# A change to a kernel

A Trainium2 kernel in raw Bass. Each change is traced through the code before it is run; then its result is given, and at the end why.

## The inputs

From the reference program:

~~~python
kernel_name = 'mk_gps_d1_gnn_r8_2c2934'
~~~

The reference program's inputs, by name, type and shape:

~~~text
x: float32 [1250, 1024]
src: int32 [40000]
dst: int32 [40000]
edge_type_8: int32 [40000]
L0_gnn_weight: float32 [8, 1024, 1024]
L0_gnn_root: float32 [1024, 1024]
L0_gnn_bias: float32 [1024]
L0_gnn_w_gate: float32 [2048, 1024]
L0_gnn_b_gate: float32 [1024]
L0_mix_Wq: float32 [1024, 1024]
L0_mix_Wk: float32 [1024, 1024]
L0_mix_Wv: float32 [1024, 1024]
L0_mix_Wg: float32 [1024, 1024]
L0_mix_bg: float32 [1024]
L0_mix_Wo: float32 [1024, 1024]
L0_ffn_W_f: float32 [1024, 2048]
L0_ffn_b_f: float32 [1024]
L0_ffn_W_i: float32 [1024, 2048]
L0_ffn_b_i: float32 [1024]
L0_ffn_W_o: float32 [1024, 2048]
L0_ffn_b_o: float32 [1024]
L0_ffn_W_c: float32 [1024, 2048]
L0_ffn_b_c: float32 [1024]
~~~

## The kernel

This version passes the check below. Parts that the changes do not touch are left out, as marked.

~~~python
from contextlib import ExitStack
import concourse.bass as bass
from concourse import mybir
F32 = mybir.dt.float32
F32R = mybir.dt.float32r
BF16 = mybir.dt.bfloat16
I16 = mybir.dt.int16
I32 = mybir.dt.int32
ALU = mybir.AluOpType
ACT = mybir.ActivationFunctionType
AX = mybir.AxisListType
N = 1250
D = 1024
E = 40000
R = 8
T = 10
P = N // T
K = D // 128
H = 512
HEAD = 64
PAIRS = D // (2 * HEAD)
EC = E // P
B = R * T
CAP = 5
SLOTS = CAP * 128
MAX_ROUNDS = -(-E // SLOTS)
SORTED = E + (MAX_ROUNDS + 1) * SLOTS
KEY = 128
NO_ROW = 4096
# ... lines 30 to 35 stand in the diff
INPUT_, CELL_, OUTPUT_ = range(3)
# ... lines 37 to 42 stand in the diff
    def __init__(self, sem):
        self.sem, self.n = sem, 0
    def inc(self, instruction):
        self.n += 1
        instruction.then_inc(self.sem, 1)
# ... lines 48 to 52 left out
def build(nc, x, src, dst, edge_type, weight, root, bias, w_gate, b_gate, Wq, Wk, Wv, Wg, bg, Wo,
          W_i, b_i, W_o, b_o, W_c, b_c, out):
    with ExitStack() as ctx:
        def sem(name):
            return ctx.enter_context(nc.semaphore(name))
# ... lines 58 to 62 left out
        ur_d = dram("ur_d", [N, D])
        zx_d = dram("zx_d", [N, D])
        acc_d = dram("acc_d", [N, D])
# ... lines 66 to 68 left out
        sorted_d = dram("sorted_d", [SORTED, 2], I32)
        def rows(t):
            return slice(t * P, (t + 1) * P)
# ... lines 72 to 74 left out
        def put(name, shape, dt=F32):
            size = {F32: 4, F32R: 4, I32: 4, BF16: 2}[dt]
            for n in shape[1:]:
                size *= n
            a = at(top[0], name, shape, dt)
            top[0] += up(size)
            return a
        ident = put("ident", [128, 128])
        iota = put("iota", [128, P])
        meta = put("meta", [128, B + 8], I32)
        inv = put("inv", [128, B])
        ksum = put("ksum", [128, PAIRS, 2])
# ... lines 87 to 92 stand in the diff
        pay = put("pay", [128, EC, 2], I32)
        pos = put("pos", [128, EC], I32)
        Whi = put("Whi", [128, K, D], F32R)
        Wlo = put("Wlo", [128, K, D], F32R)
        Wraw = put("Wraw", [128, K, D])
        free = top[0]
        aThi = put("aThi", [128, T, K, P], F32R)
        aTlo = put("aTlo", [128, T, K, P], F32R)
        io_at = top[0]
        io = put("io", [128, 2, D])
        res = put("res", [128, 2, D])
        small_at = top[0]
        kv = at(small_at, "kv", [128, PAIRS, 128])
# ... lines 106 to 108 left out
        bucket = put("bucket", [128, EC])
        node = put("node", [128, EC])
        cum = put("cum", [128, B + 1])
        per = put("per", [128, B])
        off = put("off", [128, B])
# ... lines 114 to 117 left out
        sel = at(pay_at + EC * 8, "sel", [128, EC])
        oh_node = at(step_at, "oh_node", [128, CB, P], BF16)
# ... lines 120 to 141 stand in the diff
        th = at(c_at + 2 * up(8 * K * P) + 24 * D, "th", [128, 2, D])
        zb = at(c_at + 2 * up(8 * K * P) + 32 * D, "zb", [128, 2, D])
        x1s = at(small_at, "x1s", [128, 2, D])
        ones = at(io_at, "ones", [128, P])
        before = at(io_at + 512, "before", [128, P])
        place = at(io_at + 1024, "place", [128, 2, EC])
        nobody = at(io_at + 1024 + 8 * EC, "nobody", [128, 2 * (SORTED - E) // 128], I32)
        acc = ctx.enter_context(nc.psum_tensor("acc", [128, 2, 2, H], F32))
# ... lines 150 to 155 stand in the diff
        w_hi, w_lo = sem("w_hi"), sem("w_lo")
        kstep = sem("kstep")
        x_in = [sem(f"x_in{i}") for i in range(2)]
        ln_done, xn_st = sem("ln_done"), [sem(f"xn_st{i}") for i in range(2)]
        turned, at_hi, at_lo = sem("turned"), sem("at_hi"), sem("at_lo")
        bias_in = sem("bias_in")
        evac = sem("evac")
        sig = sem("sig")
        res_st = [sem(f"res_st{i}") for i in range(2)]
        acc_st = [sem(f"acc_st{i}") for i in range(2)]
        neg, expd = sem("neg"), sem("expd")
        kv_done, kv_sb = sem("kv_done"), sem("kv_sb")
        q_turned, q_T, num_done, num_out, o_turned, ot_hi, ot_lo = (
# ... lines 169 to 175 stand in the diff
            sem(n) for n in ("cnt_oh", "cnt_mm", "inv_done", "meta_done"))
        pay_in, tables, tables_free = sem("pay_in"), sem("tables"), sem("tables_free")
        a_done, u_in = sem("a_done"), sem("u_in")
        idx_ready, oh_ready = sem("idx_ready"), sem("oh_ready")
        raw_in = [sem(f"raw_in{c}") for c in range(CAP)]
        g_zero, g_hi, g_lo, agg = sem("g_zero"), sem("g_hi"), sem("g_lo"), sem("agg")
        mean_out, m_turned, mt_hi, mt_lo, acc_free = (
            sem(n) for n in ("mean_out", "m_turned", "mt_hi", "mt_lo", "acc_free"))
        kv_zero, sort_const, keybase_done, table_step = (
            sem(n) for n in ("kv_zero", "sort_const", "keybase_done", "table_step"))
# ... lines 186 to 198 left out
        A_TILES = STAGES_A * T
        weights_a = [Wv, Wg, root, w_gate[D:2 * D, :], Wk, Wq, Wo]
# ... lines 201 to 204 left out
        LO_CREDIT, AGG_CREDIT, ACC_CREDIT = CAP, 2, 2
        block = ctx.enter_context(nc.Block())
        @block.sync
        def _(sp):
            def load_w(stage, source):
                for k in range(K):
                    if stage:
                        sp.wait_ge(w_lo, K * (stage - 1) + k + 1)
                    sp.dma_start(Wraw[:, k, :], source[k * 128:(k + 1) * 128, :]).then_inc(w_raw[k], 16)
            io_in = [Tally(x_in[0]), Tally(x_in[1])]
            res_out = [Tally(res_st[0]), Tally(res_st[1])]
            def load_io(t, source):
                io_in[t % 2].dma(sp.dma_start(io[0:P, t % 2, :], source[rows(t), :]))
# ... lines 218 to 237 stand in the diff
                    load_bias(biases_a[s])
                if s == K_:
# ... lines 240 to 245 left out
                if s == O_:
# ... lines 247 to 256 stand in the diff
                        sp.dma_start(xn_d[rows(t), :], io[0:P, t % 2, :]).then_inc(xn_st[t % 2], 16)
# ... lines 258 to 273 left out
                    if s == O_ and t >= 1 and t + 1 < T:
                        sp.wait_ge(evac, s * T + t)
                        load_io(t + 1, x)
                if s == STORED - 1:
                    for i in range(2):
                        res_out[i].wait(sp)
# ... lines 280 to 299 stand in the diff
            def load_lstm_w(s, source):
# ... lines 301 to 360 left out
        def _(pe):
# ... lines 362 to 369 left out
            def turn(source):
                for k in range(K):
                    tr = nc.tensor.transpose(tp[:, k // 4, (k % 4) * P:(k % 4 + 1) * P],
                                             source[:, k * 128:(k + 1) * 128], ident[0:P, 0:P])
                return tr
            def turn_x(t):
                pe.wait_ge(ln_done, t + 1)
                if t:
                    pe.wait_ge(at_lo, t)
                turn(io[0:P, t % 2, :]).then_inc(turned, 1)
# ... lines 380 to 387 stand in the diff
                                     io[0:P, t % 2, cols], start=(t == 0 and h % 4 == 0), stop=(t == T - 1),
                                     skip_group_check=True)
                    mm = nc.tensor.matmul(aux[:, 0, 2 * h:2 * h + 2], res[0:P, t % 2, cols], ones2[0:P, :],
                                          start=(t == 0 and h == 0), stop=(t == T - 1), skip_group_check=True)
                mm.then_inc(kv_done, 1)
# ... lines 393 to 413 left out
            def sort_sums():
                pe.wait_ge(sort_cum, 1)
                pe.wait_ge(sort_const, 3)
                nc.tensor.matmul(aux[0:P, 1, 0:B], ones[0:P, :], per[0:P, :], start=True, stop=True)
                nc.tensor.matmul(aux[0:P, 1, 128:128 + B], before[0:P, :], per[0:P, :],
                                 start=True, stop=True).then_inc(sort_sum, 1)
# ... lines 420 to 438 stand in the diff
                    turn_o(n - 2)
                if s >= Q_ and 1 <= n < T + 1 and k == 3:
# ... lines 441 to 446 stand in the diff
                    pe.wait_ge(num_out, T - 1 + t)
                elif s == Q_ and t >= 2:
                    pe.wait_ge(num_out, t - 1)
                elif q >= 2:
                    pe.wait_ge(evac, q - 1)
                if s == V_:
                    pe.wait_ge(at_lo, t + 1)
                if s == O_:
                    pe.wait_ge(ot_lo, t + 1)
                for k in range(K):
                    beside(s, t, k)
# ... lines 458 to 504 stand in the diff
                with pe.Fori(0, R - 1) as r:
                    with pe.Fori(0, T // 2) as tt:
# ... lines 507 to 573 left out
        def _(act):
            def split_w(stage, k, raw_count, free_count, raw=w_raw, free=kstep, done=w_hi):
                act.wait_ge(raw[k], raw_count)
                if free_count is not None:
                    act.wait_ge(free, free_count)
                nc.scalar.copy(Whi[:, k, :], Wraw[:, k, :]).then_inc(done, 1)
            def split_w_a(s):
                for k in range(K):
                    split_w(s, k, 16 * (s + 1), s * T * K - K + k + 1 if s else None)
            def at_tile(t):
                act.wait_ge(turned, t + 1)
                nc.scalar.copy(as_blocks(aThi[:, t, :, :]), tpv).then_inc(at_hi, 1)
            def turned_q(t):
                act.wait_ge(q_turned, t + 1)
                if t:
                    act.wait_ge(num_done, t)
                else:
                    act.wait_ge(kv_sb, KV_COPIES)
                nc.scalar.copy(as_blocks(qT[:, :, :]), tpv).then_inc(q_T, 1)
# ... lines 593 to 633 stand in the diff
                    split_w(stage, k, (stage + 1) * 16, stage * (T * K) + (k + 1 - K))
            def round_start(i, stage):
                split_relation(stage, range(K))
                for c in range(CAP):
                    hi_part(i, 0, c)
                hi_part(i + 1, 1, 0)
                means(i, 0)
                hi_part(i + 1, 1, 1)
                turned_means(i, 0)
# ... lines 643 to 662 left out
            def relation_work(i, b, stage, first=False, last=False):
                bucket_work(i, 0, b, None if first else (stage, range(4, K)))
                bucket_work(i + 1, 1, b + 1)
                with act.Fori(1, T // 2 - 1) as tt:
                    bucket_work(i + tt * 2, 0, b + tt * 2)
                    bucket_work(i + tt * 2 + 1, 1, b + tt * 2 + 1)
# ... lines 669 to 680 stand in the diff
                relation_work(i0, 0, stage0, first=True)
# ... lines 682 to 723 left out
        def _(dve):
            step = Tally(dve_step)
            def chain(instruction):
                step.inc(instruction)
                step.wait(dve)
            def split_w(k, count, hi=w_hi, done=w_lo):
                dve.wait_ge(hi, count)
                nc.vector.tensor_tensor(Wlo[:, k, :], Wraw[:, k, :], Whi[:, k, :].bitcast(F32),
                                        ALU.subtract).then_inc(done, 1)
# ... lines 733 to 749 left out
            def ln_x(t):
                dve.wait_ge(x_in[t % 2], io_count(V_, t))
                layer_norm(io[0:P, t % 2, :]).then_inc(ln_done, 1)
            def lo_of_turned(out_hi, out_lo, hi, count, done):
                dve.wait_ge(hi, count)
                nc.vector.tensor_tensor(as_blocks(out_lo), tpv, as_blocks(out_hi).bitcast(F32),
                                        ALU.subtract).then_inc(done, 1)
# ... lines 757 to 772 left out
            def sort_bucket(b):
                chain(nc.vector.tensor_scalar(onehot_b[0:P, :], bucket[0:P, :], float(b), None, ALU.is_equal))
                chain(nc.vector.tensor_tensor_scan(scan[0:P, b % 2, :], onehot_b[0:P, :], onehot_b[0:P, :],
                                                   cum[0:P, b:b + 1], ALU.add, ALU.bypass))
                step.inc(nc.vector.copy_predicated(sel[0:P, :], onehot_b[0:P, :].bitcast(I16), scan[0:P, b % 2, :]))
                chain(nc.vector.tensor_copy(cum[0:P, b + 1:b + 2], scan[0:P, b % 2, EC - 1:EC]))
            def sort_offsets():
# ... lines 780 to 784 left out
                nc.vector.tensor_tensor(off[0:P, :], off[0:P, :], cum[0:P, 0:B], ALU.subtract).then_inc(sort_off, 1)
                nc.vector.tensor_copy(meta[0:P, 0:B], base[0:P, :]).then_inc(meta_done, 1)
                chain(nc.vector.tensor_reduce(stats[0:P, 15:16], total, AX.X, ALU.max))
                chain(nc.vector.tensor_scalar(stats[0:P, 15:16], stats[0:P, 15:16], float(SLOTS - 1),
# ... lines 789 to 794 stand in the diff
                for out_oh, value, width in ((oh_node, node, P), (oh_bucket, bucket, B)):
                    nc.vector.tensor_tensor(
                        out_oh[0:P, :, :], value[0:P, n * CB:(n + 1) * CB].unsqueeze(2).to_broadcast([P, CB, width]),
# ... lines 798 to 804 stand in the diff
                return acc[0:P, slot, :, :].rearrange("p h n -> p (h n)")
            def elu_plus_one(s, t):
                n = (s - K_) * T + t
                dve.wait_ge(kstep, K * (s * T + t + 1))
                nc.vector.tensor_scalar(res[0:P, t % 2, :], product(t % 2), 0.0, None, ALU.min).then_inc(neg, 1)
# ... lines 810 to 812 left out
            def kv_to_sbuf():
                dve.wait_ge(kv_done, T)
                both = tp[:, :, :].rearrange("p h (b n) -> p (h b) n", n=128)
                for h in range(2):
                    part, cols = slice(h * HEAD, (h + 1) * HEAD), slice(h * HEAD, (h + 1) * HEAD)
                    nc.vector.tensor_copy(kv[part, :, cols], both[part, :, cols]).then_inc(kv_sb, 1)
                    nc.vector.tensor_copy(ksum[part, :, h], aux[part, 0, h:2 * PAIRS:2]).then_inc(kv_sb, 1)
# ... lines 820 to 849 left out
            def finish_tile(s, t):
# ... lines 851 to 857 left out
                elif s == O_:
                    dve.wait_ge(x_in[t % 2], io_count(O_, t))
                    nc.vector.tensor_tensor(res[0:P, t % 2, :], product(t % 2), io[0:P, t % 2, :],
                                            ALU.add).then_inc(evac, 1)
                else:
# ... lines 863 to 915 stand in the diff
                    loc_all[:, :, :], pay_all[:, :, :, 1], keybase[:, :].unsqueeze(2).to_broadcast([128, B, CAP]),
                    ALU.subtract).then_inc(table_step, 1)
                dve.wait_ge(table_step, rnd * 2 + 1)
                nc.vector.tensor_scalar(idx_all[:, :, :].bitcast(F32), loc_all[:, :, :], KEY - 0.5, float(NO_ROW),
                                        ALU.is_gt, ALU.mult).then_inc(table_step, 1)
# ... lines 921 to 934 left out
            def lo_part(i, slot, c):
                g = (slot * CAP + c) % 2
                dve.wait_ge(g_hi, i * CAP + (c + 1))
                nc.vector.tensor_tensor(Glo[:, g, :], Graw[:, c, :], Ghi[:, g, :].bitcast(F32),
                                        ALU.subtract).then_inc(g_lo, 1)
            def lo_of_means(i, slot):
# ... lines 941 to 950 stand in the diff
                for k in blocks:
                    split_w(k, stage * K + (k + 1))
            def round_start(i, stage):
                edges_of_bucket(i, 0, 0, first=True)
                edges_of_bucket(i + 1, 1, 1, first=True)
                split_relation(stage, range(K))
                for c in range(CAP):
                    lo_part(i, 0, c)
# ... lines 959 to 965 stand in the diff
                    lo_part(i + 1, 1 - slot, 2)
                    lo_part(i + 1, 1 - slot, 3)
                if early:
                    split_relation(early[0], early[1][0:2])
                if left >= 1:
                    lo_part(i + 1, 1 - slot, 4)
# ... lines 972 to 978 stand in the diff
                if left >= 1:
                    lo_of_means(i + 1, 1 - slot)
                if late:
# ... lines 982 to 1007 stand in the diff
                relation_work(i0, 0, stage0, first=True)
# ... lines 1009 to 1083 left out
        def _(pool):
# ... lines 1085 to 1096 left out
            nc.gpsimd.memset(nobody[:, :], 1 << 20).then_inc(pool_step, 1)
            pool.wait_ge(sort_const, 2)
            nc.gpsimd.affine_select(out=before[:, :], in_=before[:, :], pattern=[[1, P]], base=0,
                                    channel_multiplier=-1, compare_op=ALU.is_gt, fill=0.0).then_inc(sort_const, 1)
# ... lines 1101 to 1115 stand in the diff
                                        pay[0:P, j, :], None).then_inc(scattered, 16)
# ... lines 1117 to 1124 stand in the diff
                    for slot in range(2):
                        i = rnd * B + m * 2 + slot
                        pool.wait_ge(idx_ready, i + 1)
                        for c in range(CAP):
                            pool.wait_ge(g_lo, i * CAP + (c + 1))
                            pool.sem_inc(passed_pool, 1)
# ... lines 1131 to 1136 stand in the diff
    from concourse.bass_utils import run_bass_kernel_spmd
# ... lines 1138 to 1150 left out
~~~

## The check

Each version is built for the chip and then run in the instruction-level simulator with its race detector on. The run must end, and the outputs must be finite and agree with the reference within bounds. A version can fail by a data race, a semaphore race, a deadlock, NaN or inf, wrong values, a read of memory that it has not written, or a refusal by the build. The simulator fills memory that was never written with NaN and refuses most reads of bytes that still belong to an earlier tile.

## Change 1, to the kernel above

~~~diff
--- before.py
+++ after.py
@@ -30,6 +30,7 @@
 LN_EPS = 1e-5
 CB = 8
 COUNTS = EC // CB
+PLACES = 10
 V_, G_, ROOT_, GATEX_, K_, Q_, O_ = range(7)
 STAGES_A = 7
 STORED = 4
@@ -37,6 +38,8 @@
 STAGES_E = 3
 CONSTS = 3
 KV_COPIES = 4
+def is_first(i):
+    return isinstance(i, int) and i == 0
 def up(size):
     return (size + 31) // 32 * 32
 class Tally:
@@ -87,6 +90,7 @@
         stats = put("stats", [128, 16])
         den = put("den", [128, 16])
         ones2 = put("ones2", [128, 2])
+        idx = put("idx", [128, 2, 8], I32)
         bias_at = top[0]
         bias_sb = put("bias_sb", [128, D])
         pay_at = top[0]
@@ -120,22 +124,21 @@
         oh_bucket = at(step_at + up(CB * P * 2), "oh_bucket", [128, CB, B], BF16)
         assert top[0] <= small_at + 8096 and step_at + up(CB * P * 2) + CB * B * 2 <= small_at + 8096
         top[0] = free
-        U = put("U", [128, T, D])
         Graw = put("Graw", [128, CAP, D])
+        mTlo = put("mTlo", [128, 2, K, P], F32R)
+        mean = put("mean", [128, D])
+        mThi = put("mThi", [128, 2, K, P], F32R)
+        OH = put("OH", [128, 2, CAP, P], F32R)
         Ghi = put("Ghi", [128, 2, D], F32R)
         Glo = put("Glo", [128, 2, D], F32R)
-        mean = put("mean", [128, D])
-        mThi = put("mThi", [128, 2, K, P], F32R)
-        mTlo = put("mTlo", [128, 2, K, P], F32R)
-        OH = put("OH", [128, 2, CAP, P], F32R)
-        idx = put("idx", [128, 2, 8], I32)
+        U = put("U", [128, T, D])
         assert top[0] <= nc.sbuf_usable_end
         keybase = at(bias_at + B * CAP * 8, "keybase", [128, B])
         pay_all = at(bias_at, "pay_all", [128, B, CAP, 2], I32)
         idx_all = at(pay_at, "idx_all", [128, B, CAP], I32)
         loc_all = at(pay_at + up(B * CAP * 4), "loc_all", [128, B, CAP])
         assert 2 * up(B * CAP * 4) <= EC * 12
-        c_at = free + T * D * 4
+        c_at = free
         uThi = at(c_at, "uThi", [128, 2, K, P], F32R)
         uTlo = at(c_at + up(8 * K * P), "uTlo", [128, 2, K, P], F32R)
         ld = at(c_at + 2 * up(8 * K * P), "ld", [128, 2, 3, D])
@@ -150,6 +153,7 @@
         tp = ctx.enter_context(nc.psum_tensor("tp", [128, 2, H], F32))
         aux = ctx.enter_context(nc.psum_tensor("aux", [128, 2, H], F32))
         tpv = tp[:, :, 0:4 * P]
+        degrees = aux[0:P, 1, 256:256 + B]
         def as_blocks(a):
             return a.rearrange("p (h b) n -> p h (b n)", h=2)
         w_raw = [sem(f"w_raw{k}") for k in range(K)]
@@ -169,7 +173,7 @@
             sem(n) for n in ("q_turned", "q_T", "num_done", "num_out", "o_turned", "ot_hi", "ot_lo"))
         const, edges_in, sent = sem("const"), sem("edges_in"), sem("sent")
         dve_step, pool_step = sem("dve_step"), sem("pool_step")
-        passed_dve, passed_pool, passed_sp = sem("passed_dve"), sem("passed_pool"), sem("passed_sp")
+        passed_dve, passed_pool = sem("passed_dve"), sem("passed_pool")
         sort_cum, sort_sum, sort_off, pos_done, scattered = (
             sem(n) for n in ("sort_cum", "sort_sum", "sort_off", "pos_done", "scattered"))
         cnt_oh, cnt_mm, inv_done, meta_done = (
@@ -218,20 +222,13 @@
             def load_bias(source):
                 sp.dma_start(bias_sb[0:P, :], source.rearrange("(o n) -> o n", o=1)
                              .to_broadcast([P, D])).then_inc(bias_in, 16)
-            def load_payloads(rnd):
-                with sp.Fori(0, B) as b:
-                    first = sp.value_load(meta[0:1, bass.ds(b, 1)], min_val=0, max_val=E) + rnd * SLOTS
-                    sp.dma_start(pay_all[:, bass.ds(b, 1), :, :].rearrange("p o c e -> p (o c e)"),
-                                 sorted_d[bass.ds(first, SLOTS), :].rearrange("(p c) e -> p (c e)", p=128)
-                                 ).then_inc(pay_in, 16)
             load_io(0, x)
             for i, a in enumerate((src, dst, edge_type)):
                 sp.dma_start(raw_edges[0:P, i, :], a.rearrange("(p c) -> p c", p=P)).then_inc(edges_in, 16)
             load_w(0, weights_a[0])
             load_io(1, x)
             for s in range(STAGES_A):
-                if s + 1 < STAGES_A:
-                    load_w(s + 1, weights_a[s + 1])
+                load_w(s + 1, weights_a[s + 1] if s + 1 < STAGES_A else weight[0])
                 if s in biases_a:
                     if s > G_:
                         sp.wait_ge(evac, s * T)
@@ -247,10 +244,6 @@
                     for t in range(2):
                         sp.wait_ge(num_out, T - 1 + t)
                         load_io(t, x)
-                    sp.wait_ge(scattered, 16 * EC)
-                    sp.wait_ge(evac, STORED * T)
-                    sp.wait_ge(meta_done, 2)
-                    load_payloads(0)
                 for t in range(T):
                     if s == V_:
                         sp.wait_ge(ln_done, t + 1)
@@ -280,20 +273,25 @@
                         sp.wait_ge(xn_st[i], 16 * (T // 2))
                     sp.wait_ge(pos_done, 1)
                     sp.wait_ge(sent, 16)
-            for k in range(K):
-                sp.wait_ge(w_lo, K * (STAGES_A - 1) + k + 1)
+            sp.wait_ge(evac, A_TILES)
+            sp.wait_ge(kstep, A_TILES * K)
+            sp.wait_ge(acc_st[0], 16 * (T // 2))
+            sp.wait_ge(acc_st[1], 16 * (T // 2))
+            for t in range(T):
+                sp.dma_start(U[0:P, t, :], ur_d[rows(t), :]).then_inc(u_in, 16)
+            sp.wait_ge(meta_done, 2)
             rounds = sp.value_load(meta[0:1, B:B + 1], min_val=1, max_val=MAX_ROUNDS)
             all_w = weight.rearrange("r i o -> (r i) o")
+            def load_relation(r, w0):
+                for k in range(K):
+                    sp.wait_ge(w_lo, w0 + k)
+                    sp.dma_start(Wraw[:, k, :], all_w[bass.ds(r * D + k * 128, 128), :]).then_inc(w_raw[k], 16)
             with sp.Fori(0, rounds) as rnd:
-                with sp.Fori(0, R) as r:
-                    w0 = (rnd * R + r + STAGES_A - 1) * K + 1
-                    for k in range(K):
-                        sp.wait_ge(w_lo, w0 + k)
-                        sp.dma_start(Wraw[:, k, :], all_w[bass.ds(r * D + k * 128, 128), :]).then_inc(w_raw[k], 16)
+                w0 = (rnd * R + (STAGES_A - 1)) * K + 1
+                with sp.Fori(1, R) as r:
+                    load_relation(r, w0 + r * K)
                 with sp.If(rnd + 1 < rounds):
-                    sp.wait_ge(tables, rnd + 1)
-                    sp.sem_inc(passed_sp, 1)
-                    load_payloads(rnd + 1)
+                    load_relation(0, w0 + R * K)
             def load_gate_tile(t):
                 for i, a in enumerate((zx_d, xn_d, acc_d)):
                     sp.dma_start(ld[0:P, t % 2, i, :], a[rows(t), :]).then_inc(ld_in[t % 2], 16)
@@ -380,8 +378,6 @@
             def kv_tile(t):
                 pe.wait_ge(evac, K_ * T + t + 1)
                 pe.wait_ge(x_in[t % 2], io_count(K_, t))
-                if t == 0:
-                    pe.wait_ge(inv_done, 2)
                 for h in range(PAIRS):
                     cols = slice(h * 128, (h + 1) * 128)
                     nc.tensor.matmul(tp[:, h // 4, (h % 4) * 128:(h % 4 + 1) * 128], res[0:P, t % 2, cols],
@@ -420,19 +416,45 @@
             def count_step(n):
                 pe.wait_ge(cnt_oh, 2 * (n + 1))
                 for j in range(CB):
-                    mm = nc.tensor.matmul(aux[0:P, 0, 0:B], oh_node[0:P, j, :], oh_bucket[0:P, j, :],
+                    mm = nc.tensor.matmul(degrees, oh_node[0:P, j, :], oh_bucket[0:P, j, :],
                                           start=(n == 0 and j == 0), stop=(n == COUNTS - 1 and j == CB - 1))
                 mm.then_inc(cnt_mm, 1)
+            def sums(i, slot, blocks):
+                for c in blocks:
+                    if c == 0:
+                        pe.wait_ge(oh_ready, i + 1)
+                        if is_first(i):
+                            pe.wait_ge(inv_done, 2)
+                        else:
+                            pe.wait_ge(mean_out, i)
+                    g = (slot * CAP + c) % 2
+                    pe.wait_ge(g_lo, i * CAP + (c + 1 + LO_CREDIT))
+                    for part, start, stop in ((Ghi, c == 0, False), (Glo, False, c == CAP - 1)):
+                        for h in range(2):
+                            mm = nc.tensor.matmul(aux[0:P, h, :], OH[:, slot, c, :],
+                                                  part[:, g, h * H:(h + 1) * H], start=start, stop=stop)
+                    mm.then_inc(agg, 1)
+            def turn_mean(i):
+                pe.wait_ge(mean_out, i + 1)
+                if not is_first(i):
+                    pe.wait_ge(mt_lo, i)
+                turn(mean[0:P, :]).then_inc(m_turned, 1)
+            def beside_product(i, slot, k):
+                if k % 2 == 0:
+                    if k < 6:
+                        sums(i, slot, range(k, min(k + 2, CAP)))
+                    else:
+                        turn_mean(i)
             def beside(s, t, k):
                 if s == V_ and t + 1 < T and k == 4:
                     turn_x(t + 1)
                 if s == ROOT_ and t == 0 and k == 0:
                     sort_sums()
-                if s in (ROOT_, GATEX_) and k % 4 == 3:
-                    count_step(((s - ROOT_) * T + t) * 2 + k // 4)
-                if s == K_ and t >= 1 and k == 2:
+                if s in (GATEX_, K_) and k in (5, 7):
+                    count_step(((s - GATEX_) * T + t) * 2 + (k - 5) // 2)
+                if s == K_ and t >= 1 and k == 4:
                     kv_tile(t - 1)
-                if s == Q_ and t == 0 and k == 2:
+                if s == Q_ and t == 0 and k == 4:
                     kv_tile(T - 1)
                 n = (s - Q_) * T + t
                 if s >= Q_ and 2 <= n < T + 2 and k == 1:
@@ -441,6 +463,8 @@
                     turn_q(n - 1)
                 if s >= Q_ and 1 <= n < T + 1 and k == 6:
                     numerator(n - 1)
+                if (s, t) == (O_, T - 1):
+                    beside_product(0, 0, k)
             def tile_a(s, t):
                 q = s * T + t
                 if s == O_ and t < 2:
@@ -458,47 +482,25 @@
                     if t == 0:
                         pe.wait_ge(w_lo, K * s + k + 1)
                     split_product(t % 2, aThi[:, t, k, :], aTlo[:, t, k, :], k)
+            pe.sem_inc(agg, AGG_CREDIT)
+            pe.sem_inc(acc_free, ACC_CREDIT)
             pe.wait_ge(const, CONSTS)
             turn_x(0)
             for s in range(STAGES_A):
                 for t in range(T):
                     tile_a(s, t)
-            def sums(i, slot, blocks):
-                for c in blocks:
-                    if c == 0:
-                        pe.wait_ge(oh_ready, i + 1)
-                        if not (isinstance(i, int) and i == 0):
-                            pe.wait_ge(mean_out, i)
-                    g = (slot * CAP + c) % 2
-                    pe.wait_ge(g_lo, i * CAP + (c + 1 + LO_CREDIT))
-                    for part, start, stop in ((Ghi, c == 0, False), (Glo, False, c == CAP - 1)):
-                        for h in range(2):
-                            mm = nc.tensor.matmul(aux[0:P, h, :], OH[:, slot, c, :],
-                                                  part[:, g, h * H:(h + 1) * H], start=start, stop=stop)
-                    mm.then_inc(agg, 1)
-            def turn_mean(i):
-                pe.wait_ge(mean_out, i + 1)
-                if not (isinstance(i, int) and i == 0):
-                    pe.wait_ge(mt_lo, i)
-                turn(mean[0:P, :]).then_inc(m_turned, 1)
             def bucket_step(i, slot, weight_count, last=False):
                 for k in range(K):
-                    if not last and k % 2 == 0:
-                        if k < 6:
-                            sums(i + 1, 1 - slot, range(k, min(k + 2, CAP)))
-                        else:
-                            turn_mean(i + 1)
+                    if not last:
+                        beside_product(i + 1, 1 - slot, k)
                     if k == 0:
                         pe.wait_ge(mt_lo, i + 1)
                         pe.wait_ge(acc_free, i + 1)
                     pe.wait_ge(w_lo, weight_count + k)
                     split_product(slot, mThi[:, slot, k, :], mTlo[:, slot, k, :], k)
             pe.wait_ge(evac, A_TILES)
-            pe.sem_inc(agg, AGG_CREDIT)
             pe.wait_ge(meta_done, 2)
             rounds = pe.value_load(meta[0:1, B:B + 1], min_val=1, max_val=MAX_ROUNDS)
-            sums(0, 0, range(CAP))
-            turn_mean(0)
             with pe.Fori(0, rounds) as rnd:
                 i0 = rnd * B
                 w0 = (rnd * R + STAGES_A) * K + 1
@@ -593,41 +595,19 @@
             def turned_o(t):
                 act.wait_ge(o_turned, t + 1)
                 nc.scalar.copy(as_blocks(aThi[:, t, :, :]), tpv).then_inc(ot_hi, 1)
-            at_tile(0)
-            split_w_a(0)
-            for s in range(STAGES_A):
-                for t in range(T):
-                    n = (s - Q_) * T + t
-                    if s == V_ and t + 1 < T:
-                        at_tile(t + 1)
-                    if s >= Q_ and 2 <= n < T + 2:
-                        turned_o(n - 2)
-                    if s >= Q_ and 1 <= n < T + 1:
-                        turned_q(n - 1)
-                    if t == T - 1 and s + 1 < STAGES_A:
-                        split_w_a(s + 1)
-                    if s == G_:
-                        act.wait_ge(evac, s * T + t + 1)
-                        nc.scalar.activation(res[0:P, t % 2, :], res[0:P, t % 2, :], ACT.Sigmoid).then_inc(sig, 1)
-                    if s in (K_, Q_):
-                        act.wait_ge(neg, (s - K_) * T + t + 1)
-                        nc.scalar.activation(res[0:P, t % 2, :], res[0:P, t % 2, :], ACT.Exp).then_inc(expd, 1)
-                    if s == O_:
-                        act.wait_ge(evac, s * T + t + 1)
-                        act.dma_start(acc_d[rows(t), :], res[0:P, t % 2, :]).then_inc(acc_st[t % 2], 16)
             def hi_part(i, slot, c):
                 act.wait_ge(raw_in[c], (i + 1) * 16)
                 act.wait_ge(agg, i * CAP + (c + 1))
                 nc.scalar.copy(Ghi[:, (slot * CAP + c) % 2, :], Graw[:, c, :]).then_inc(g_hi, 1)
             def means(i, b):
                 act.wait_ge(agg, i * CAP + (CAP + AGG_CREDIT))
-                if not (isinstance(i, int) and i == 0):
+                if not is_first(i):
                     act.wait_ge(m_turned, i)
                 nc.scalar.activation(mean[0:P, :], aux[0:P, :, :].rearrange("p h n -> p (h n)"), ACT.Copy,
                                      scale=inv[0:P, bass.ds(b, 1)]).then_inc(mean_out, 1)
             def turned_means(i, slot):
                 act.wait_ge(m_turned, i + 1)
-                act.wait_ge(kstep, i * K + (A_TILES - 1) * K)
+                act.wait_ge(kstep, A_TILES * K if is_first(i) else i * K + (A_TILES - 1) * K)
                 nc.scalar.copy(as_blocks(mThi[:, slot, :, :]), tpv).then_inc(mt_hi, 1)
             def split_relation(stage, blocks):
                 for k in blocks:
@@ -669,12 +649,47 @@
                 bucket_work(i + (T - 2), 0, b + (T - 2), left=1 if last else 2)
                 if not last:
                     bucket_work(i + (T - 1), 1, b + (T - 1), late=(stage + 1, range(4)))
-            act.wait_ge(a_done, 1)
-            act.dma_start(U[0:P, :, :], ur_d.rearrange("(t p) n -> p t n", p=P)).then_inc(u_in, 16)
-            act.wait_ge(inv_done, 2)
+            at_tile(0)
+            split_w_a(0)
+            for s in range(STAGES_A):
+                for t in range(T):
+                    n = (s - Q_) * T + t
+                    if s == V_ and t + 1 < T:
+                        at_tile(t + 1)
+                    if s >= Q_ and 2 <= n < T + 2:
+                        turned_o(n - 2)
+                    if s >= Q_ and 1 <= n < T + 1:
+                        turned_q(n - 1)
+                    if t == T - 1 and s + 1 < STAGES_A:
+                        split_w_a(s + 1)
+                    if (s, t) == (O_, T - 2):
+                        act.wait_ge(kstep, (O_ * T + 6) * K)
+                        hi_part(0, 0, 0)
+                        hi_part(0, 0, 1)
+                    if (s, t) == (O_, T - 1):
+                        act.wait_ge(inv_done, 2)
+                        hi_part(0, 0, 2)
+                        hi_part(0, 0, 3)
+                        split_relation(STAGES_A, range(0, 2))
+                        hi_part(0, 0, 4)
+                        split_relation(STAGES_A, range(2, 4))
+                        hi_part(1, 1, 0)
+                        means(0, 0)
+                        hi_part(1, 1, 1)
+                        split_relation(STAGES_A, range(4, 6))
+                        turned_means(0, 0)
+                        split_relation(STAGES_A, range(6, K))
+                    if s == G_:
+                        act.wait_ge(evac, s * T + t + 1)
+                        nc.scalar.activation(res[0:P, t % 2, :], res[0:P, t % 2, :], ACT.Sigmoid).then_inc(sig, 1)
+                    if s in (K_, Q_):
+                        act.wait_ge(neg, (s - K_) * T + t + 1)
+                        nc.scalar.activation(res[0:P, t % 2, :], res[0:P, t % 2, :], ACT.Exp).then_inc(expd, 1)
+                    if s == O_:
+                        act.wait_ge(evac, s * T + t + 1)
+                        act.dma_start(acc_d[rows(t), :], res[0:P, t % 2, :]).then_inc(acc_st[t % 2], 16)
             act.wait_ge(meta_done, 2)
             rounds = act.value_load(meta[0:1, B:B + 1], min_val=1, max_val=MAX_ROUNDS)
-            round_start(0, STAGES_A)
             with act.Fori(0, rounds) as rnd:
                 i0 = rnd * B
                 stage0 = rnd * R + STAGES_A
@@ -789,6 +804,17 @@
                                               1.0 / SLOTS, ALU.add, ALU.mult))
                 nc.vector.tensor_scalar(meta[0:P, B:B + 1], stats[0:P, 15:16], -0.4995, None,
                                         ALU.add).then_inc(meta_done, 1)
+            def place_buckets(first, count):
+                def offsets(b):
+                    return nc.vector.tensor_scalar(place[0:P, b % 2, :], bucket[0:P, :], float(b),
+                                                   off[0:P, b:b + 1], ALU.is_equal, ALU.mult)
+                chain(offsets(first))
+                for b in range(first, first + count):
+                    if b + 1 < first + count:
+                        step.inc(offsets(b + 1))
+                    chain(nc.vector.tensor_tensor(sel[0:P, :], sel[0:P, :], place[0:P, b % 2, :], ALU.add))
+                if first + count == B:
+                    nc.vector.tensor_copy(pos[0:P, :], sel[0:P, :]).then_inc(pos_done, 1)
             def count_step(n):
                 if n:
                     dve.wait_ge(cnt_mm, n)
@@ -798,7 +824,7 @@
                         iota[0:P, 0:width].unsqueeze(1).to_broadcast([P, CB, width]), ALU.is_equal).then_inc(cnt_oh, 1)
             def in_degrees():
                 dve.wait_ge(cnt_mm, COUNTS)
-                nc.vector.tensor_scalar(inv[0:P, :], aux[0:P, 0, 0:B], 1.0, None, ALU.max).then_inc(inv_done, 1)
+                nc.vector.tensor_scalar(inv[0:P, :], degrees, 1.0, None, ALU.max).then_inc(inv_done, 1)
                 dve.wait_ge(inv_done, 1)
                 nc.vector.reciprocal(inv[0:P, :], inv[0:P, :]).then_inc(inv_done, 1)
             def product(slot):
@@ -863,53 +889,6 @@
                     dve.wait_ge(bias_in, 16 * s)
                     nc.vector.tensor_tensor(res[0:P, t % 2, :], product(t % 2), bias_sb[0:P, :],
                                             ALU.add).then_inc(evac, 1)
-            ln_x(0)
-            lo_of_turned(aThi[:, 0, :, :], aTlo[:, 0, :, :], at_hi, 1, at_lo)
-            for k in range(K):
-                split_w(k, k + 1)
-            for s in range(STAGES_A):
-                for t in range(T):
-                    n = (s - Q_) * T + t
-                    if s == V_ and t + 1 < T:
-                        ln_x(t + 1)
-                    if s == V_ and t == 0:
-                        edges_prepare()
-                    if s == V_ and t + 1 < T:
-                        lo_of_turned(aThi[:, t + 1, :, :], aTlo[:, t + 1, :, :], at_hi, t + 2, at_lo)
-                    if s == V_:
-                        for b in range(3 * t, 3 * t + 3):
-                            sort_bucket(b)
-                    if s == G_:
-                        for b in range(3 * T + 5 * t, 3 * T + 5 * t + 5):
-                            sort_bucket(b)
-                        if t == T - 1:
-                            nc.vector.tensor_tensor(per[0:P, :], cum[0:P, 1:B + 1], cum[0:P, 0:B],
-                                                    ALU.subtract).then_inc(sort_cum, 1)
-                    if (s, t) == (ROOT_, 0):
-                        sort_offsets()
-                    if s in (ROOT_, GATEX_):
-                        for n2 in range(2):
-                            count_step(((s - ROOT_) * T + t) * 2 + n2)
-                    if (s, t) == (K_, 0):
-                        in_degrees()
-                        dve.wait_ge(pos_done, 1)
-                        nc.vector.memset(kv[:, :, :], 0.0).then_inc(kv_zero, 1)
-                        nc.vector.memset(ksum[:, :, :], 0.0).then_inc(kv_zero, 1)
-                        dve.wait_ge(kv_zero, 2)
-                    if (s, t) == (Q_, 0):
-                        kv_to_sbuf()
-                    if s >= Q_ and 2 <= n < T + 2:
-                        lo_of_turned(aThi[:, n - 2, :, :], aTlo[:, n - 2, :, :], ot_hi, n - 1, ot_lo)
-                    if s >= Q_ and 1 <= n < T + 1:
-                        attend(n - 1)
-                    if t == T - 1 and s + 1 < STAGES_A:
-                        for k in range(K):
-                            split_w(k, K * (s + 1) + k + 1)
-                    finish_tile(s, t)
-            dve.wait_ge(acc_st[0], 16 * (T // 2))
-            dve.wait_ge(acc_st[1], 16 * (T // 2))
-            dve.wait_ge(evac, A_TILES)
-            dve.sem_inc(a_done, 1)
             def tables_of_round(rnd):
                 dve.wait_ge(pay_in, (rnd + 1) * (16 * B))
                 nc.vector.tensor_tensor(
@@ -941,10 +920,11 @@
                 dve.wait_ge(mt_hi, i + 1)
                 nc.vector.tensor_tensor(as_blocks(mTlo[:, slot, :, :]), tpv,
                                         as_blocks(mThi[:, slot, :, :]).bitcast(F32), ALU.subtract).then_inc(mt_lo, 1)
-            def u_add(i, slot, t):
+            def u_add(i, slot, t, first=False):
                 dve.wait_ge(kstep, i * K + (A_TILES + 1) * K)
+                if first:
+                    dve.wait_ge(u_in, (t + 1) * 16)
                 dve.sem_inc(passed_dve, 1)
-                dve.wait_ge(acc_free, ACC_CREDIT)
                 u = U[0:P, bass.ds(t, 1), :].rearrange("p o n -> p (o n)")
                 nc.vector.tensor_tensor(u, product(slot), u, ALU.add).then_inc(acc_free, 1)
             def split_relation(stage, blocks):
@@ -959,7 +939,8 @@
                 lo_part(i + 1, 1, 0)
                 lo_part(i + 1, 1, 1)
                 lo_of_means(i, 0)
-            def bucket_work(i, slot, b, t, early=None, late=None, left=2):
+            def bucket_work(i, slot, b, t, early=None, late=None, left=2,
+                            first=False):
                 if left >= 2:
                     edges_of_bucket(i + 2, slot, b + 2)
                 if left >= 1:
@@ -972,7 +953,7 @@
                 if early:
                     split_relation(early[0], early[1][2:4])
                 if t is not None:
-                    u_add(i - 1, 1 - slot, t)
+                    u_add(i - 1, 1 - slot, t, first)
                 if left >= 2:
                     lo_part(i + 2, slot, 0)
                     lo_part(i + 2, slot, 1)
@@ -982,26 +963,83 @@
                     split_relation(late[0], late[1])
             def relation_work(i, b, stage, first=False, last=False):
                 bucket_work(i, 0, b, None if first else T - 1, None if first else (stage, range(4, K)))
-                bucket_work(i + 1, 1, b + 1, 0)
+                bucket_work(i + 1, 1, b + 1, 0, first=first)
                 with dve.Fori(1, T // 2 - 1) as tt:
-                    bucket_work(i + tt * 2, 0, b + tt * 2, tt * 2 - 1)
-                    bucket_work(i + tt * 2 + 1, 1, b + tt * 2 + 1, tt * 2)
-                bucket_work(i + (T - 2), 0, b + (T - 2), T - 3, left=1 if last else 2)
+                    bucket_work(i + tt * 2, 0, b + tt * 2, tt * 2 - 1, first=first)
+                    bucket_work(i + tt * 2 + 1, 1, b + tt * 2 + 1, tt * 2, first=first)
+                bucket_work(i + (T - 2), 0, b + (T - 2), T - 3, left=1 if last else 2, first=first)
                 if last:
                     bucket_work(i + (T - 1), 1, b + (T - 1), T - 2, left=0)
                 else:
-                    bucket_work(i + (T - 1), 1, b + (T - 1), T - 2, late=(stage + 1, range(4)))
-            dve.wait_ge(keybase_done, 1)
-            dve.wait_ge(pay_in, 16 * B)
-            nc.vector.memset(Graw[:, :, :], 0.0).then_inc(g_zero, 1)
-            tables_of_round(0)
-            dve.wait_ge(g_zero, 1)
-            dve.sem_inc(g_lo, LO_CREDIT)
+                    bucket_work(i + (T - 1), 1, b + (T - 1), T - 2, late=(stage + 1, range(4)), first=first)
+            ln_x(0)
+            lo_of_turned(aThi[:, 0, :, :], aTlo[:, 0, :, :], at_hi, 1, at_lo)
+            for k in range(K):
+                split_w(k, k + 1)
+            for s in range(STAGES_A):
+                for t in range(T):
+                    n = (s - Q_) * T + t
+                    if s == V_ and t + 1 < T:
+                        ln_x(t + 1)
+                    if s == V_ and t == 0:
+                        edges_prepare()
+                    if s == V_ and t + 1 < T:
+                        lo_of_turned(aThi[:, t + 1, :, :], aTlo[:, t + 1, :, :], at_hi, t + 2, at_lo)
+                    if s == V_:
+                        for b in range(3 * t, 3 * t + 3):
+                            sort_bucket(b)
+                    if s == G_:
+                        for b in range(3 * T + 5 * t, 3 * T + 5 * t + 5):
+                            sort_bucket(b)
+                        if t == T - 1:
+                            nc.vector.tensor_tensor(per[0:P, :], cum[0:P, 1:B + 1], cum[0:P, 0:B],
+                                                    ALU.subtract).then_inc(sort_cum, 1)
+                    if (s, t) == (ROOT_, 0):
+                        sort_offsets()
+                    if s == ROOT_ and t < B // PLACES:
+                        place_buckets(t * PLACES, PLACES)
+                    if s in (GATEX_, K_):
+                        for n2 in range(2):
+                            count_step(((s - GATEX_) * T + t) * 2 + n2)
+                    if (s, t) == (Q_, 0):
+                        in_degrees()
+                        nc.vector.memset(kv[:, :, :], 0.0).then_inc(kv_zero, 1)
+                        nc.vector.memset(ksum[:, :, :], 0.0).then_inc(kv_zero, 1)
+                        dve.wait_ge(kv_zero, 2)
+                        kv_to_sbuf()
+                    if (s, t) == (O_, 3):
+                        dve.wait_ge(keybase_done, 1)
+                        tables_of_round(0)
+                    if (s, t) == (O_, T - 3):
+                        dve.wait_ge(kstep, (O_ * T + 6) * K)
+                        dve.sem_inc(g_lo, LO_CREDIT)
+                        edges_of_bucket(0, 0, 0, first=True)
+                        edges_of_bucket(1, 1, 1, first=True)
+                    if (s, t) == (O_, T - 2):
+                        lo_part(0, 0, 0)
+                        lo_part(0, 0, 1)
+                    if (s, t) == (O_, T - 1):
+                        lo_part(0, 0, 2)
+                        lo_part(0, 0, 3)
+                        split_relation(STAGES_A, range(0, 2))
+                        lo_part(0, 0, 4)
+                        split_relation(STAGES_A, range(2, 4))
+                        lo_part(1, 1, 0)
+                        lo_part(1, 1, 1)
+                        split_relation(STAGES_A, range(4, 6))
+                        lo_of_means(0, 0)
+                    if s >= Q_ and 2 <= n < T + 2:
+                        lo_of_turned(aThi[:, n - 2, :, :], aTlo[:, n - 2, :, :], ot_hi, n - 1, ot_lo)
+                    if s >= Q_ and 1 <= n < T + 1:
+                        attend(n - 1)
+                    if t == T - 1 and s + 1 < STAGES_A:
+                        for k in range(K):
+                            split_w(k, K * (s + 1) + k + 1)
+                    finish_tile(s, t)
+                    if (s, t) == (O_, T - 1):
+                        split_relation(STAGES_A, range(6, K))
             dve.wait_ge(meta_done, 2)
             rounds = dve.value_load(meta[0:1, B:B + 1], min_val=1, max_val=MAX_ROUNDS)
-            round_start(0, STAGES_A)
-            dve.wait_ge(u_in, 16)
-            dve.sem_inc(acc_free, ACC_CREDIT)
             with dve.Fori(0, rounds) as rnd:
                 i0 = rnd * B
                 stage0 = rnd * R + STAGES_A
@@ -1101,15 +1139,6 @@
             pool.wait_ge(pool_step, 2)
             pool.dma_start(sorted_d[E:SORTED, :].rearrange("(p n) c -> p (n c)", p=128),
                            nobody[:, :]).then_inc(sent, 16)
-            pool.wait_ge(sort_off, 1)
-            for b in range(B):
-                nc.gpsimd.tensor_scalar(place[0:P, b % 2, :], bucket[0:P, :], float(b), off[0:P, b:b + 1],
-                                        ALU.is_equal, ALU.mult).then_inc(pool_step, 1)
-                pool.wait_ge(pool_step, 2 * b + 3)
-                nc.gpsimd.tensor_tensor(sel[0:P, :], sel[0:P, :], place[0:P, b % 2, :],
-                                        ALU.add).then_inc(pool_step, 1)
-                pool.wait_ge(pool_step, 2 * b + 4)
-            nc.gpsimd.tensor_copy(pos[0:P, :], sel[0:P, :]).then_inc(pos_done, 1)
             pool.wait_ge(pos_done, 1)
             for j in range(EC):
                 pool.indirect_dma_start(sorted_d, bass.IndirectOffsetOnAxis(ap=pos[0:P, j:j + 1], axis=0),
@@ -1117,8 +1146,19 @@
             pool.wait_ge(evac, STORED * T)
             nc.gpsimd.iota(keybase[:, :], pattern=[[KEY, B]], base=0, channel_multiplier=0,
                            allow_small_or_imprecise_dtypes=True).then_inc(keybase_done, 1)
+            def load_payloads(rnd):
+                with pool.Fori(0, B) as b:
+                    first = pool.value_load(meta[0:1, bass.ds(b, 1)], min_val=0, max_val=E) + rnd * SLOTS
+                    pool.dma_start(pay_all[:, bass.ds(b, 1), :, :].rearrange("p o c e -> p (o c e)"),
+                                   sorted_d[bass.ds(first, SLOTS), :].rearrange("(p c) e -> p (c e)", p=128)
+                                   ).then_inc(pay_in, 16)
+            pool.wait_ge(scattered, 16 * EC)
+            pool.wait_ge(sent, 16)
+            pool.wait_ge(meta_done, 2)
+            load_payloads(0)
+            pool.wait_ge(kstep, (O_ * T + 6) * K)
+            nc.gpsimd.memset(Graw[:, :, :], 0.0).then_inc(g_zero, 1)
             pool.wait_ge(g_zero, 1)
-            pool.wait_ge(meta_done, 2)
             rounds = pool.value_load(meta[0:1, B:B + 1], min_val=1, max_val=MAX_ROUNDS)
             with pool.Fori(0, rounds) as rnd:
                 with pool.Fori(0, B // 2) as m:
@@ -1131,6 +1171,10 @@
                             pool.indirect_dma_start(
                                 Graw[:, c, :], None, xn_d, bass.IndirectOffsetOnAxis(ap=idx[:, slot, c:c + 1], axis=0),
                                 bounds_check=N - 1, oob_is_err=False).then_inc(raw_in[c], 16)
+                with pool.If(rnd + 1 < rounds):
+                    pool.wait_ge(tables, rnd + 1)
+                    pool.sem_inc(passed_pool, 1)
+                    load_payloads(rnd + 1)
 def kernel(**inputs):
     import numpy as np
     import concourse.bacc as bacc
~~~

### Trace

1. Hunks in order.
- Constants: `PLACES = 10`, `is_first`.
- SBUF: `idx` becomes a persistent `put`; Graw, mTlo, mean, mThi, OH, Ghi, Glo, U are laid out anew from `free`; `c_at = free`.
- PSUM: `degrees` is aux bank 1, columns 256:336.
- SP: `passed_sp` and the payload loader leave; `load_w(7, weight[0])` is added; U is loaded by ten DMAs on `u_in`; relation loads start at r=1.
- PE: counts move to GATEX and K, kv_tile to k=4; the credit for acc_free moves to PE, and agg's to an earlier place on PE; bucket 0's sums run beside O tile 9.
- ACT and DVE: the first round's start is woven into O; placing moves to DVE; u_add loses its acc_free wait and gains a `u_in` wait under `first`.
- Pool: placing leaves; payload loads and the Graw memset arrive.

2. Layout, as offsets from `free`. Phase A: aThi 0..40000 (4000 per tile), aTlo 40000..80000, io to 88192, res to 96384, small from there. New: Graw 0..20480, mTlo ..28480, mean ..32576, mThi ..40576, OH ..45600 (5000 rounded to 5024), Ghi ..53792, Glo ..61984, U ..102944. `free` is 512+512+352+320+64+64+64+32+64+4096+2560+1280+98304 = 108224, so the end is 211168, under the about 208 KiB that the Trainium skill's SBUF page leaves after the DMA scratch. The buffers are the same ones reordered, idx included.

3. Do early round-0 writes hit live aT tiles? The memset of Graw, OH and Ghi wait `kstep >= (O_*T+6)*K` = 528, meaning O tiles 0..5 are finished: aThi below 24000 and aTlo below 64000. Graw, OH, Ghi and Glo (61984 at most) fit. mean spans aThi tiles 7 and 8; `means(0,0)` waits agg 7, which needs c=4 inside tile 9, and matmuls complete in order. mThi waits `A_TILES * K` = 560, and mTlo follows mt_hi. U's DMAs wait evac 70, kstep 560 and both acc_st. This placement is sound.

4. Does O tile 9 deadlock? PE k=0 sums c=0,1 need g_lo 6 and 7: credit 5 plus the lo_parts of (O,8), whose hi_parts need agg 1 and 2, the credit. k=2 needs c=2,3: agg 3 and 4 come from k=0. ACT's splits of k=0,1 need kstep 553 and 554, already reached. hi_part 4 needs agg 5, from k=2. Splits 2,3 precede k=4. hi_part(1,1,0) needs agg 6 and raw_in[0] 32; Pool's gather needs g_lo 6. means needs agg 7 after k=4; hi_part(1,1,1) also 7. Splits 4,5 are possible before k=6, where turn_mean wants mean_out 1. turned_means then waits 560, reached without further help. DVE's order matches ACT's. No cycle.

5. Counts: COUNTS = 320/8 = 40 and two stages give 10*2*2 = 40. First index 0, last (10+9)*2+1 = 39. kv_tile writes aux bank 0 and degrees stay in bank 1, so the dropped `inv_done` wait of kv_tile has nothing left to protect. `in_degrees` at (Q_,0) runs before kv_sb, so numerator comes later.

6. Placing on DVE: 8 tiles of 10 buckets. `chain(offsets(first))` waits; offsets(b+1) writes the other place half while sel reads half b%2; the next chain waits for both. `off` was written before several later chained DVE instructions, and DVE is a strict FIFO. pos shares sel's address exactly, with equal extents. The deleted `dve.wait_ge(pos_done, 1)` guarded kv against Pool's reads of bucket; those reads are now DVE's own. Sound.

7. Payload loads on Pool: `scattered`, `sent`, `meta_done` and evac are waited on Pool itself, and tables_of_round waits the full 16*80. Weight counts: stage 7 waits w_raw 128, the eighth load per k; `w0 + r*K` for r=1 is 57, one more than all K*7 = 56 of stage 6. Credits: PE's acc_free increment precedes kstep, on which u_add waits, so the two incrementers are ordered.

8. U: the old code had one DMA and `dve.wait_ge(u_in, 16)`. Now SP issues, with no wait between,
`sp.dma_start(U[0:P, t, :], ur_d[rows(t), :]).then_inc(u_in, 16)` for t = 0..9, and DVE does `dve.wait_ge(u_in, (t + 1) * 16)`. Is 16 proof that tile 0 landed? The Trainium skill's DMA page says completion is not FIFO per issuing engine, and that two DMAs in flight sharing a semaphore can fill each other's count. It also says the engine count is the largest divisor up to 16; 125 partitions gives 5, so each DMA posts 11 at once. Two issued DMAs post 22, so `>= 16` passes with no byte of tile 0 landed. For t=4, 80 is equally met by eight early shares of 11. Only 160 would be unambiguous, and t=9 is the only tile with that threshold. Nothing between SP's issues or on DVE orders these increments.

9. Tile 9: relation_work(first=True) covers t = 0..8, the last being `T - 2` at 144. Tile 9 is added by the next relation's `bucket_work(i, 0, b, None if first else T - 1, ...)`, which passes no `first`, so no wait for 160 exists there. DVE does wait indirectly on later Wraw loads of the SP queue; whether such completions cover the earlier U loads is not settled here. If they do not, this is a data race, met later than step 8's.

10. Contrast inside the kernel: w_raw has one semaphore per k, raw_in one per c, x_in and acc_st one per slot, while pay_in is waited as a total. `u_in` is the only semaphore shown whose concurrent DMAs are waited at partial totals.

11. Phase E: uThi to zb now end at 16000+32768+8192 = 56960, below U at 61984. x1s at 96384 lies over U tiles 8 and 9; its uses are left out, so no finding rests on it.

12. Weighing: the first offence met is the u_in wait at bucket 1, where increments of ten unordered DMAs can meet the threshold. It stands on every schedule because the ten are issued back to back. Tile 9's add, which has no `u_in` wait of its own, comes nine buckets later. Expected forecast: a semaphore race on `u_in`. The remaining doubt is that a simulator treating one queue's DMAs as ordered would let both through.

Verdict before the run: it fails with a semaphore race (chance of passing: 17 in 100).

### Result

The version failed with a semaphore race.

~~~text
SemaphoreRace: DVE (I-12410) waits for semaphore $157 u_in >= 16, which can be met by SP (I-429) (incremented it to 16) and also by SP (I-438) (incremented it to 160): on hardware the wait may pass after either.
~~~

## Trying a fix

Step 8 found this: DVE's first `u_in >= 16` can be met after SP's I-429 (count 16) or I-438 (count 160). The wait must count all ten loads; since `t` is a loop value in `dve.Fori`, the full total is simpler than ten semaphores, and covers step 9's tile 9.

~~~diff
--- before.py
+++ after.py
@@ -924,5 +924,5 @@
                 dve.wait_ge(kstep, i * K + (A_TILES + 1) * K)
                 if first:
-                    dve.wait_ge(u_in, (t + 1) * 16)
+                    dve.wait_ge(u_in, T * 16)
                 dve.sem_inc(passed_dve, 1)
                 u = U[0:P, bass.ds(t, 1), :].rearrange("p o n -> p (o n)")
~~~

Ten loads of 16 give exactly 160, so no increment stays uncounted, and the wait before tile 0 also precedes tile 9's add. SP's loads depend on nothing after that add, so no deadlock follows. The remaining risk is a second fault hidden behind this one, above all `x1s` now lying over U tiles 8 and 9 in the left-out last phase. A pass is more likely than not. Chance of passing: 70 in 100.

The patched version passed the check.

The run confirms that a wait for all ten loads ends the race; it was not run on a chip. The patch cures the fault and keeps the split, but DVE's first add no longer overlaps the later loads. "The wait must count all ten loads" holds only for one shared count whose loads are not ordered among themselves: a semaphore per tile, its loop unrolled, would also do. The forecast's "in the left-out last phase" is a guess.

## Why change 1 failed

The rule that decides the case is in the Trainium skill's DMA page: DMAs in flight that share a semaphore fill each other's count, and completion is not FIFO per issuing engine. Before the change one DMA filled U and DVE waited for its 16, which was the whole sum.

By the page's rule a run on the chip could give wrong values: `u_add` could read U before its bytes land, or the late DMA could overwrite the sum (not run).

The trace in hindsight. Step 8 decided it, and its 11, 22 and 88 against 80 recount. Step 4 has false words. It says the splits of k=0,1 need 553 and 554, "already reached": tile 8 ends at 69*8 = 552, and agg 4 comes before tile 9's k=0 product, so those counts come from tile 9's own k=0 and k=1. PE reaches them without ACT's help, so its conclusion holds. Step 2's sum assumes that `top[0]` begins at 0, which is left out; step 11 leaves x1s open because its uses are left out.

The result settles the closing doubt for this wait: the checker does not treat the increments of these ten DMAs of one queue as ordered. Step 9's tile 9 was never reported; in the patched version the wait for 160 before tile 0 precedes every add on DVE.

To carry over. When one DMA is split into several on one semaphore, check that every wait asks for the sum of all that may be in flight, or that each has its own semaphore; a partial count names no particular DMA among those that nothing orders. An increment left uncounted is safe if it is ordered after the wait or after the increments that the wait counts.
